# Message stage of the first graph layer: PSUM layout of the per-window node sums, and filler matmuls that keep the TensorE clock up

A Trainium2 kernel in raw Bass, reviewed for correctness before it was run.

## The reference

~~~python
import numpy as np
import jax
import jax.numpy as jnp
def _softmax(x, axis=-1):
    return jax.nn.softmax(x, axis=axis)
def _gelu(x):
    return jax.nn.gelu(x, approximate=True)
def _silu(x):
    return jax.nn.silu(x)
def _sigmoid(x):
    return jax.nn.sigmoid(x)
def _layernorm(x, axis=-1, eps=1e-05):
    m = jnp.mean(x, axis=axis, keepdims=True)
    v = jnp.var(x, axis=axis, keepdims=True)
    return (x - m) / jnp.sqrt(v + eps)
def _scatter_add(tgt, idx, src, axis=0):
    return tgt.at[idx].add(src)
def _segment_sum(src, seg, n):
    return jax.ops.segment_sum(src, seg, n)
kernel_name = 'mk_gnn_resnorm_d2_gnn_r8_6b9563'
def setup_inputs(seed: int=0):
    np.random.seed(seed)
    _w = jnp.asarray
    def _rec_inputs():
        import jax
        import jax.numpy as jnp
        _gk = jax.random.key(seed)
        x = -0.0001006 + 1 * jax.random.normal(jax.random.fold_in(_gk, 1), (6250, 96), jnp.float32)
        _s = jax.random.randint(jax.random.fold_in(_gk, 2), (100000,), 0, 6250, jnp.int32)
        _d = jax.random.randint(jax.random.fold_in(_gk, 3), (100000,), 0, 6250, jnp.int32)
        _loop = jnp.arange(6250, dtype=jnp.int32)
        src = jnp.concatenate([_s, _d, _loop])
        dst = jnp.concatenate([_d, _s, _loop])
        _o = jnp.argsort(dst, stable=True)
        src = src[_o]
        dst = dst[_o]
        edge_attr_4 = 0.000714719 + 1.00021 * jax.random.normal(jax.random.fold_in(_gk, 11), (206250, 4), jnp.float32)
        return (x, src, dst, edge_attr_4)
    x, src, dst, edge_attr_4 = _rec_inputs()
    def _L0_gnn_setup():
        import jax, jax.numpy as jnp
        import numpy as np
        EPS = 1e-05
        def _mlp(h, W, b, gamma, beta):
            h = jax.nn.relu(h @ W + b)
            mu = jnp.mean(h, axis=0)
            var = jnp.mean(jnp.square(h - mu), axis=0)
            return gamma * (h - mu) * jax.lax.rsqrt(var + EPS) + beta
        key = jax.random.key(seed)
        ks = jax.random.split(key, 10)
        N, E, C_in, C_out, E_dim = (6250, 100000, 96, 96, 4)
        x = jax.random.normal(ks[0], (N, C_in), dtype=jnp.float32)
        edge_index = jax.random.randint(ks[1], (2, E), 0, N, dtype=jnp.int64)
        edge_attr = jax.random.normal(ks[2], (E, E_dim), dtype=jnp.float32)
        s = lambda fan_in: 1.0 / np.sqrt(fan_in)
        W_node = jax.random.uniform(ks[3], (C_in, C_out), jnp.float32, -s(C_in), s(C_in))
        b_node = jnp.zeros((C_out,), jnp.float32)
        g_node = jnp.ones((C_out,), jnp.float32)
        beta_node = jnp.zeros((C_out,), jnp.float32)
        W_edge = jax.random.uniform(ks[4], (E_dim, C_out), jnp.float32, -s(E_dim), s(E_dim))
        b_edge = jnp.zeros((C_out,), jnp.float32)
        g_edge = jnp.ones((C_out,), jnp.float32)
        beta_edge = jnp.zeros((C_out,), jnp.float32)
        M_in = 2 * C_in + C_out
        W_msg = jax.random.uniform(ks[5], (M_in, C_out), jnp.float32, -s(M_in), s(M_in))
        b_msg = jnp.zeros((C_out,), jnp.float32)
        g_msg = jnp.ones((C_out,), jnp.float32)
        beta_msg = jnp.zeros((C_out,), jnp.float32)
        return dict(x=x, edge_index=edge_index, edge_attr=edge_attr, W_node=W_node, b_node=b_node, g_node=g_node, beta_node=beta_node, W_edge=W_edge, b_edge=b_edge, g_edge=g_edge, beta_edge=beta_edge, W_msg=W_msg, b_msg=b_msg, g_msg=g_msg, beta_msg=beta_msg)
    _L0_gnn_all = _L0_gnn_setup()
    _L0_gnn_in = {k: v for k, v in _L0_gnn_all.items() if k in ('W_node', 'b_node', 'g_node', 'beta_node', 'W_edge', 'b_edge', 'g_edge', 'beta_edge', 'W_msg', 'b_msg', 'g_msg', 'beta_msg')}
    del _L0_gnn_all
    def _L1_gnn_setup():
        import jax, jax.numpy as jnp
        import numpy as np
        N_NODES = 6250
        N_EDGES = 100000
        DIM = 96
        HEADS = 4
        LAYERS = 3
        NEG_SLOPE = 0.2
        def _gat_layer(x, src, dst, W, a_src, a_dst, b):
            N = x.shape[0]
            H, C = a_src.shape
            h = (x @ W).reshape(N, H, C)
            alpha_s = jnp.einsum('nhc,hc->nh', h, a_src)
            alpha_d = jnp.einsum('nhc,hc->nh', h, a_dst)
            e = jax.nn.leaky_relu(alpha_s[src] + alpha_d[dst], NEG_SLOPE)
            m = jax.ops.segment_max(e, dst, num_segments=N)
            m = jnp.where(jnp.isfinite(m), m, 0.0)
            ex = jnp.exp(e - m[dst])
            den = jax.ops.segment_sum(ex, dst, num_segments=N)
            alpha = ex / (den[dst] + 1e-16)
            msg = h[src] * alpha[:, :, None]
            out = jax.ops.segment_sum(msg, dst, num_segments=N)
            return out.reshape(N, H * C) + b
        key = jax.random.key(seed)
        ks = jax.random.split(key, 6)
        C = DIM // HEADS
        x = jax.random.normal(ks[0], (N_NODES, DIM), dtype=jnp.float32)
        edge_index = jax.random.randint(ks[1], (2, N_EDGES), 0, N_NODES, dtype=jnp.int32)
        W = jax.random.normal(ks[2], (LAYERS, DIM, DIM), dtype=jnp.float32) * (1.0 / np.sqrt(DIM))
        att_src = jax.random.normal(ks[3], (LAYERS, HEADS, C), dtype=jnp.float32) * (1.0 / np.sqrt(C))
        att_dst = jax.random.normal(ks[4], (LAYERS, HEADS, C), dtype=jnp.float32) * (1.0 / np.sqrt(C))
        bias = jnp.zeros((LAYERS, DIM), dtype=jnp.float32)
        return {'x': x, 'edge_index': edge_index, 'W': W, 'att_src': att_src, 'att_dst': att_dst, 'bias': bias}
    _L1_gnn_all = _L1_gnn_setup()
    _L1_gnn_in = {k: v for k, v in _L1_gnn_all.items() if k in ('W', 'att_src', 'att_dst', 'bias')}
    del _L1_gnn_all
    return {'x': x, 'src': src, 'dst': dst, 'edge_attr_4': edge_attr_4, 'L0_gnn_W_node': _L0_gnn_in['W_node'], 'L0_gnn_b_node': _L0_gnn_in['b_node'], 'L0_gnn_g_node': _L0_gnn_in['g_node'], 'L0_gnn_beta_node': _L0_gnn_in['beta_node'], 'L0_gnn_W_edge': _L0_gnn_in['W_edge'], 'L0_gnn_b_edge': _L0_gnn_in['b_edge'], 'L0_gnn_g_edge': _L0_gnn_in['g_edge'], 'L0_gnn_beta_edge': _L0_gnn_in['beta_edge'], 'L0_gnn_W_msg': _L0_gnn_in['W_msg'], 'L0_gnn_b_msg': _L0_gnn_in['b_msg'], 'L0_gnn_g_msg': _L0_gnn_in['g_msg'], 'L0_gnn_beta_msg': _L0_gnn_in['beta_msg'], 'L1_gnn_W': _L1_gnn_in['W'], 'L1_gnn_att_src': _L1_gnn_in['att_src'], 'L1_gnn_att_dst': _L1_gnn_in['att_dst'], 'L1_gnn_bias': _L1_gnn_in['bias']}
def reference(x, src, dst, edge_attr_4, L0_gnn_W_node, L0_gnn_b_node, L0_gnn_g_node, L0_gnn_beta_node, L0_gnn_W_edge, L0_gnn_b_edge, L0_gnn_g_edge, L0_gnn_beta_edge, L0_gnn_W_msg, L0_gnn_b_msg, L0_gnn_g_msg, L0_gnn_beta_msg, L1_gnn_W, L1_gnn_att_src, L1_gnn_att_dst, L1_gnn_bias):
    import jax
    import jax.numpy as jnp
    def _L0_gnn_ref(x, edge_index, edge_attr, W_node, b_node, g_node, beta_node, W_edge, b_edge, g_edge, beta_edge, W_msg, b_msg, g_msg, beta_msg):
        import jax, jax.numpy as jnp
        import numpy as np
        EPS = 1e-05
        def _mlp(h, W, b, gamma, beta):
            h = jax.nn.relu(h @ W + b)
            mu = jnp.mean(h, axis=0)
            var = jnp.mean(jnp.square(h - mu), axis=0)
            return gamma * (h - mu) * jax.lax.rsqrt(var + EPS) + beta
        node_feat = _mlp(x, W_node, b_node, g_node, beta_node)
        edge_feat = _mlp(edge_attr, W_edge, b_edge, g_edge, beta_edge)
        row, col = (edge_index[0], edge_index[1])
        message = jnp.concatenate([x[row], x[col], edge_feat], axis=1)
        message = _mlp(message, W_msg, b_msg, g_msg, beta_msg)
        agg = jax.ops.segment_sum(message, col, num_segments=node_feat.shape[0])
        return agg + node_feat
    def _L1_gnn_ref(x, edge_index, W, att_src, att_dst, bias):
        import jax, jax.numpy as jnp
        import numpy as np
        N_NODES = 6250
        N_EDGES = 100000
        DIM = 96
        HEADS = 4
        LAYERS = 3
        NEG_SLOPE = 0.2
        def _gat_layer(x, src, dst, W, a_src, a_dst, b):
            N = x.shape[0]
            H, C = a_src.shape
            h = (x @ W).reshape(N, H, C)
            alpha_s = jnp.einsum('nhc,hc->nh', h, a_src)
            alpha_d = jnp.einsum('nhc,hc->nh', h, a_dst)
            e = jax.nn.leaky_relu(alpha_s[src] + alpha_d[dst], NEG_SLOPE)
            m = jax.ops.segment_max(e, dst, num_segments=N)
            m = jnp.where(jnp.isfinite(m), m, 0.0)
            ex = jnp.exp(e - m[dst])
            den = jax.ops.segment_sum(ex, dst, num_segments=N)
            alpha = ex / (den[dst] + 1e-16)
            msg = h[src] * alpha[:, :, None]
            out = jax.ops.segment_sum(msg, dst, num_segments=N)
            return out.reshape(N, H * C) + b
        src = edge_index[0]
        dst = edge_index[1]
        for l in range(W.shape[0]):
            x = jax.nn.relu(_gat_layer(x, src, dst, W[l], att_src[l], att_dst[l], bias[l]))
        return x
    edge_index = jnp.stack([src, dst])
    x = _layernorm(x + _L0_gnn_ref(x, edge_index, edge_attr_4, L0_gnn_W_node, L0_gnn_b_node, L0_gnn_g_node, L0_gnn_beta_node, L0_gnn_W_edge, L0_gnn_b_edge, L0_gnn_g_edge, L0_gnn_beta_edge, L0_gnn_W_msg, L0_gnn_b_msg, L0_gnn_g_msg, L0_gnn_beta_msg), axis=-1)
    x = _layernorm(x + _L1_gnn_ref(x, edge_index, L1_gnn_W, L1_gnn_att_src, L1_gnn_att_dst, L1_gnn_bias), axis=-1)
    return x
_drawn_inputs = setup_inputs
def setup_inputs(seed=0):
    import zlib
    import numpy as np
    out = dict(_drawn_inputs(seed))
    spreads = {'L0_gnn_b_node': (0.0, 0.8),
     'L0_gnn_g_node': (1.0, 0.6),
     'L0_gnn_beta_node': (0.0, 0.8),
     'L0_gnn_b_edge': (0.0, 0.1),
     'L0_gnn_g_edge': (1.0, 0.2),
     'L0_gnn_beta_edge': (0.0, 0.389),
     'L0_gnn_b_msg': (0.0, 0.1),
     'L0_gnn_g_msg': (1.0, 0.2),
     'L0_gnn_beta_msg': (0.0, 0.1),
     'L1_gnn_bias': (0.0, 0.1)}
    factors = {'L1_gnn_att_dst': 8.0}
    for name, (base, spread) in spreads.items():
        noise = np.random.default_rng([zlib.crc32(name.encode()), seed]).standard_normal(out[name].shape)
        drawn = base * np.exp(spread * noise) if base else spread * noise
        out[name] = jnp.asarray(drawn.astype(out[name].dtype))
    for name, factor in factors.items():
        out[name] = (out[name] * factor).astype(out[name].dtype)
    return out
~~~

## The kernel before

This version passed the check below.

Parts that the change does not touch are left out, as marked.

~~~python
from contextlib import ExitStack
import concourse.bass as bass
from concourse import mybir
ALU = mybir.AluOpType
ACT = mybir.ActivationFunctionType
AX = mybir.AxisListType
F32 = mybir.dt.float32
I32 = mybir.dt.int32
BF16 = mybir.dt.bfloat16
P = 128
N, E, D, DE = 6250, 206250, 96, 4
LAYERS, H = 3, 4
C = D // H
EPS = 1e-5
SLOPE = 0.2
GAIN = 1 / SLOPE - 1
TPG = 7
GE = P * TPG
NG = -(-E // GE)
EPAD = NG * GE
NT = -(-N // P)
NPAD = NT * P
RING = 8
RING_M = 32
TOLD_M = 16
IDX_M = 4
CHUNK = 8
CHUNKS_A_GROUP = 13
NC = -(-NG // CHUNK)
IW = CHUNK * TPG
LAG = 4
LAG_M = 28
PACE_M = RING_M + RING_M // 8
WA = 32
NWA = NPAD // WA
SPARE_A = 2
TW = D + 1 + H
WX = TW + H
MW = D + 1
ROW_A = D + 4
TBW = WA + 4
PARTS = [(0, 0), (1, 0), (2, 0), (0, 1), (1, 1), (0, 2)]
KE = len(PARTS) * DE
KD = KE + 2
DIGIT = 7
QUADS_A = [[("row", -4), ("row", -3), ("row", -2), ("row", -1)],
# ... lines 47 to 51 left out
QUADS_M = [[("ready", -1), ("ready", 0), ("ready", 1), ("slot_m", -1)],
# ... lines 53 to 56 left out
LISTW = 64
AT_A, AT_M = 0, 4 * len(QUADS_A)
TOP = EPAD
BACK, STEPS_AT = 4, 8
PAIRS = NG * NWA // 2 + 2
LIST = -(-PAIRS // P) * P
CH = 512
FULL = E // CH
SPAN = 8
SURE = 4
KG = -(-NG // P)
MASKED = -1e30
FLOOR = 1e20
PENALTY = 3e30
PADDED = 1e9
def gnn_kernel(nc, x, xT, src, dst, dstg, edgeT, Wn, bn, gn, betan, We, be, ge, betae,
               Wm, bm, gm, betam, Wl, WlT, att_src, att_dst, bias, out):
    with ExitStack() as ctx:
        def sb(name, shape, dt=F32):
            return ctx.enter_context(nc.sbuf_tensor(name, shape, dt))
        def dram(name, shape, dt=F32):
            return nc.dram_tensor(name, shape, dt).ap()
        names = []
        def sem(name):
            names.append(name)
            return ctx.enter_context(nc.semaphore(name))
# ... lines 83 to 101 left out
        XT = sb("XT", [D + 1, NPAD + WA])
# ... lines 103 to 114 left out
        ps = ctx.enter_context(nc.psum_tensor("ps", [P, 8, 512], F32))
# ... lines 116 to 127 left out
 cols=sb("cols", [D, 8]),
            We6=sb("sWe6", [KE, D]), We_b=sb("sWe_b", [KE, D], BF16), We_dst=sb("sWe_dst", [KD, P], BF16),
            WT=sb("sWT", [D, LAYERS, D]), att=sb("att", [D, LAYERS, 2 * H]),
# ... lines 131 to 145 left out
        SEG = EPAD * DE // P
# ... lines 147 to 152 left out
        DSEG = EPAD // P
# ... lines 154 to 167 left out
        FIELDS = ("q", "group", "base", "ready", "slot", "slot_m", "edges", "row", "table", "window", "shift", "node")
        of = {f: work[:, 5120 + 8 * k:5120 + 8 * k + STEPS_AT] for k, f in enumerate(FIELDS)}
        INTS = ("group", "ring", "ring_m", "base", "window", "table")
# ... lines 171 to 188 left out
        TB = 4
        NB = -(-NT // TB)
# ... lines 191 to 194 left out
        with nc.Block() as block:
# ... lines 196 to 265 left out
            def _(pe):
# ... lines 267 to 275 left out
                EARLY, LATER = NB - 5, NB - 3
# ... lines 277 to 310 left out
            def _(dve):
# ... lines 312 to 420 left out
                with dve.Fori(0, chunks) as c:
# ... lines 422 to 427 left out
                    OPS = 15
# ... lines 429 to 466 left out
                dve.tensor_copy(w_all[0:D, :, TW:WX], got_w[:, :, 1, :])
        shared = {f"gat{k}": sem(f"gat{k}") for k in range(TOLD_M)}
        shared |= {n: sem(n) for n in ("idx0", "idx1", "landed", "paced", "done", "freed")}
        cleared = [v for n, v in shared.items() if not n.startswith("gat")]
        def wait_positive(eng, counted, value, register):
            eng.reg_alu(register, value, 0, ALU.max)
# ... lines 473 to 502 left out
        def release(sp, g):
            _, (end,) = nc.values_load_multi_w_load_instructions(
                ends[0:1, bass.ds(g, 1)], engines=[sp.engine], min_val=1, max_val=NG * (NWA + 1),
                skip_runtime_bounds_check_because="every group has one step or more, and no more than the windows")
            wait_positive(sp, shared["done"], end, sp_wanted)
            sp.sem_inc(shared["freed"], 1)
        def keep_clock(pe, n):
            weights, moving = ident[:].bitcast(BF16)[:, 0:P], ident[:].bitcast(BF16).unsqueeze(1).broadcast_to([P, 2, 2 * P])
            for _ in range(n):
                pe.matmul(ps[:, 7, :].rearrange("p (b n) -> p b n", b=2), weights, moving, start=True, stop=True)
        def edge_block(quads, at_quads, table, width, emit, passes):
            s_idx = [emit.sems[f"idx{k}"] for k in range(2)]
            s_gat = [emit.sems[f"gat{k}"] for k in range(RING)]
            landed, paced, done, freed = (emit.sems[n] for n in ("landed", "paced", "done", "freed"))
            with nc.Block() as block:
                @block.sync
                def _(sp):
# ... lines 520 to 531 left out
                    SPAN_G = 2 * CHUNK
                    LOOPS = (NG - LAG - RING) // SPAN_G
# ... lines 534 to 580 left out
        TAIL = E - FULL * CH
        MACRO = FULL // SPAN
        REST = FULL - MACRO * SPAN
        e_in = work[0:KE, 0:SPAN * CH].bitcast(BF16).rearrange("p (b n) -> p b n", b=2)
        relu_u = work[0:D, 4704:4704 + 4 * CH].rearrange("p (b n) -> p b n", b=4)
        RING_END = RING_M * TPG * D
        estat = store[0:D, RING_END:RING_END + (FULL + 1) * 6].rearrange("p (n s) -> p n s", s=6)
        eq = work[:, 0:2 * TPG * WA].rearrange("p (s j n) -> p s j n", s=2, j=TPG)
        uT = work[:, 448:448 + 2 * GE].rearrange("p (s e) -> p s e", s=2)
        squares = work[:, 2240:2240 + TPG * D].rearrange("p (j c) -> p j c", j=TPG)
# ... lines 591 to 593 left out
        vsum = work[:, 4704:4704 + TPG * D].rearrange("p (j c) -> p j c", j=TPG)
        rr = work[:, 5376:5376 + 2 * TPG * MW].rearrange("p (s j c) -> p s j c", s=2, j=TPG)
        edges_in = work[0:KD, 6752:6752 + GE].bitcast(BF16).rearrange("p (s e) -> p s e", s=2)
        b_in = work[D:, 7648:7648 + 2 * D].rearrange("p (s c) -> p s c", s=2)
        inside = small[:, 44:44 + 2 * TPG].rearrange("p (s j) -> p s j", s=2)
        selects = select[:].rearrange("p b k -> p (b k)")
        HALVES = [(0, 4), (4, TPG)]
# ... lines 601 to 622 left out
        NODE_BANKS = [4, 5, 6, 0, 1, 2, 3]
# ... lines 624 to 626 left out
        with nc.Block() as block:
            @block.sync
            def _(sp):
# ... lines 630 to 653 left out
                def hand_over(k, half_turns):
                    sp.wait_ge(shared[f"gat{k}"], half_turns * (16 * TPG) + 16 * TPG)
                    sp.sem_inc(shared["landed"], TPG)
                for g in range(LAG_M):
                    hand_over(g % TOLD_M, g // TOLD_M)
                    if g % CHUNK == CHUNK - 1:
                        load_indices(g // CHUNK + IDX_M, g // CHUNK)
                LOOPS = (NG - LAG_M - RING_M) // RING_M
                with sp.Fori(0, LOOPS) as i:
                    for u in range(RING_M):
                        k = LAG_M + u
                        hand_over(k % TOLD_M, i * (RING_M // TOLD_M) + k // TOLD_M)
                        if k % CHUNK == CHUNK - 1:
                            load_indices(i * IDX_M + k // CHUNK + IDX_M, k // CHUNK % IDX_M)
                        release(sp, i * RING_M + u)
                for g in range(LAG_M + LOOPS * RING_M, NG):
                    hand_over(g % TOLD_M, g // TOLD_M)
                    if g % CHUNK == CHUNK - 1 and g // CHUNK + IDX_M < NC:
                        load_indices(g // CHUNK + IDX_M, g // CHUNK % IDX_M)
                    if g - LAG_M + RING_M < NG:
                        release(sp, g - LAG_M)
            @block.gpsimd
            def _(pool):
                def gather(g, k, turn):
                    if k % CHUNK == 0:
                        pool.wait_ge(s_midx[k // CHUNK], turn * 16 + 16)
                    if not (isinstance(turn, int) and turn == 0 and k < TOLD_M):
                        pool.wait_ge(shared[f"gat{k % TOLD_M}"], (turn * (RING_M // TOLD_M) + k // TOLD_M) * (16 * TPG))
                        pool.sem_inc(shared["paced"], 1)
                    for j in range(TPG):
                        at = k % CHUNK * TPG + j
                        pool.indirect_dma_start(store[:, (k * TPG + j) * D:(k * TPG + j + 1) * D], None, table_m,
                                                bass.IndirectOffsetOnAxis(ap=idx[:, k // CHUNK, at:at + 1], axis=0)).then_inc(shared[f"gat{k % TOLD_M}"], 16)
                pool.wait_ge(s_tab, 16)
                for g in range(RING_M):
                    if g == 8:
                        pool.wait_ge(s_parts, 16 * (len(PARTS) + 2))
                    if g == 12:
                        pool.wait_ge(s_tab_b, 16 * 2)
                    if g > 3:
                        pool.wait_ge(s_u, CHUNKS_A_GROUP * (g - 3))
                    gather(g, g, 0)
                def gather_later(i, k):
                    pool.wait_ge(shared["freed"], i * RING_M + (k - (RING_M - 1)))
                    pool.wait_ge(m_sems["u_ready"], i * PACE_M + (k + k // 8 + 1 - PACE_M))
                    gather(None, k, i)
                with pool.Fori(1, NG // RING_M) as i:
                    for k in range(RING_M):
                        gather_later(i, k)
                for k in range(NG % RING_M):
                    gather_later(NG // RING_M, k)
            @block.tensor
            def _(pe):
                s = m_sems
                def chunk(b, j, k, n=CH):
                    pe.matmul(bank(k % 4, D, n), wt["We_dst"][0:KE, 0:D], e_in[:, b, j * CH:j * CH + n],
                              start=True, stop=True).then_inc(s_u, 1)
                def node_product(b):
                    for t in tiles[b]:
                        last = pe.matmul(ps[:, node_bank(b), (t - tiles[b][0]) * D:(t - tiles[b][0] + 1) * D], XT[:, t * P:(t + 1) * P],
                                         node_fix[:], start=True, stop=True)
                    last.then_inc(s_node, 1)
                pe.wait_ge(s_nodes, 9)
                pe.matmul(ps[0:D + 1, 6, 0:D], lift_n[:], ident[0:D, 0:D], start=True, stop=True).then_inc(s_nfix, 1)
                for b in range(2):
                    pe.wait_ge(s_ein[b], 16)
                    for j in range(SPAN):
                        k = b * SPAN + j
                        if k >= 4:
                            pe.wait_ge(s_ru, k - 3)
                        chunk(b, j, k)
                with pe.Fori(1, MACRO // 2) as i:
                    for b in range(2):
                        pe.wait_ge(s_ein[b], 16 * i + 16)
                        for j in range(SPAN):
                            pe.wait_ge(s_ru, 2 * SPAN * i + (b * SPAN + j - 3))
                            chunk(b, j, j)
                pe.wait_ge(s_ein[0], 16 * (MACRO // 2) + 16)
                for j in range(REST + 1):
                    k = MACRO * SPAN + j
                    pe.wait_ge(s_ru, k - 3)
                    chunk(0, j, k, CH if j < REST else TAIL)
                pe.wait_ge(s_nfix, 2)
                for b in range(len(NODE_BANKS)):
                    if b == 3:
                        pe.wait_ge(s_ru, FULL + 1)
                    node_product(b)
                pe.wait_ge(s_ew, 7)
                pe.matmul(ps[:, 7, 0:D], lift[:], wt["W3"][:], start=True, stop=False)
                pe.matmul(ps[:, 7, 0:D], ones[0:1, 0:P], rowsb[0:1, 2, :], start=False, stop=True).then_inc(s_c1, 1)
                for b in range(len(NODE_BANKS), NB):
                    pe.wait_ge(s_node_added, b + 1 - len(NODE_BANKS))
                    node_product(b)
                pe.wait_ge(s_node_added, NB)
                pe.wait_ge(s_weights_m, 1)
                def edge_product(q, par):
                    pe.wait_ge(s_edges[par], q * 8 + (16 - 8 * par))
                    if not (isinstance(q, int) and q < 2):
                        pe.wait_ge(s["ut_ready"], q - 1)
                        pe.wait_ge(s["eqt_ready"], q - 1)
                    for half in range(2):
                        last = pe.matmul(bank(2 * par + half, P, GE // 2), wt["We_dst"][:],
                                         edges_in[:, par, half * (GE // 2):(half + 1) * (GE // 2)], start=True, stop=True)
                    last.then_inc(s["u_ready"], 1)
                def message_product(k, par):
                    pe.wait_ge(s["eqt_ready"], k + 1)
                    pe.wait_ge(s["ut_ready"], k + 1)
                    pe.wait_ge(s["win_ready"], k + 1)
                    if not (isinstance(k, int) and k == 0):
                        pe.wait_ge(s["v_ready"], k)
                    both_parts = uT[:, par].rearrange("p (e j) -> p j e", j=TPG)
                    for half, (j0, j1) in enumerate(HALVES):
                        for j in range(j0, j1):
                            last = pe.matmul(ps[:, 4 + half, (j - j0) * D:(j - j0 + 1) * D], both_parts[:, j, :], weights[:, par],
                                             start=True, stop=True)
                        last.then_inc(s["pre_ready"], 1)
                def node_sums(k, par):
                    pe.wait_ge(s["rr_ready"], k + 1)
                    if not (isinstance(k, int) and k < 2):
                        pe.wait_ge(shared["done"], k - 1)
                    for j in range(TPG):
                        last = pe.matmul(ps[0:MW, 6 + par, 0:WA], rr[:, par, j, :], eq[:, par, j, :], start=(j == 0), stop=(j == TPG - 1))
                    last.then_inc(s["s_ready"], 1)
                def step(q, par, live, at):
                    if live(0):
                        edge_product(q, par)
                    if live(1):
                        message_product(q - 1, (par - 1) % 2)
                    if live(2):
                        node_sums(q - 2, (par - 2) % 2)
                take_pairs(pe, QUADS_M, AT_M, (), step)
            @block.scalar
            def _(act):
                s = m_sems
                def chunk(k, n=CH):
                    nc.scalar.activation(relu_u[:, k % 4, 0:n], bank(k % 4, D, n), ACT.Relu,
                                         bias=cols[:, 3:4]).then_inc(s_ru, 1)
                act.wait_ge(s_nodes, 3)
                nc.scalar.activation(small[0:D, 43:44], small[0:D, 43:44], ACT.Sqrt).then_inc(s_nodes, 1)
                act.preload_act_table(ACT.Exp)
                for k in range(8):
                    act.wait_ge(s_u, k + 1)
                    if k >= 4:
                        act.wait_ge(s_st, k - 3)
                    chunk(k)
                with act.Fori(1, FULL // 8) as i:
                    for j in range(8):
                        act.wait_ge(s_u, 8 * i + j + 1)
                        act.wait_ge(s_st, 8 * i + (j - 3))
                        chunk(j)
                for k in range(FULL // 8 * 8, FULL + 1):
                    act.wait_ge(s_u, k + 1)
                    act.wait_ge(s_st, k - 3)
                    chunk(k, CH if k < FULL else TAIL)
                act.wait_ge(s_ew, 3)
                nc.scalar.activation(small[0:D, 32:34], small[0:D, 34:36], ACT.Sqrt).then_inc(s_sq, 1)
                act.preload_act_table(ACT.Exp)
                def load_edges(par, column):
                    act.dma_start(edges_in[:, par, :], edge_parts[:, bass.ds(column, GE)]).then_inc(s_edges[par], 16)
                def load_b(par, node):
                    act.dma_start(b_in[:, par, :], table_b[bass.ds(node, WA), :]).then_inc(s_bin[par], 16)
                act.wait_ge(s_tab_b, 16 * 2)
                first = listed(act, QUADS_M, AT_M, (4,), 0)
                for par in range(2):
                    load_edges(par, first["edges", par])
                    load_b(par, first["node", par])
                def edge_relu(q, par):
                    act.wait_ge(s["u_ready"], q + 1)
                    if not (isinstance(q, int) and q < 2):
                        act.wait_ge(s["pre_ready"], 2 * q - 2)
                    nc.scalar.activation(uT[0:D, par].rearrange("p (b n) -> p b n", b=2), ps[0:D, 2 * par:2 * par + 2, 0:GE // 2], ACT.Relu,
                                         bias=cols[:, 3:4]).then_inc(s["ut_ready"], 1)
                def square(k, par):
                    act.wait_ge(s["rr_ready"], k + 1)
                    if not (isinstance(k, int) and k == 0):
                        act.wait_ge(s["squares_added"], k)
                    nc.scalar.activation(squares, rr[:, par, :, 0:D], ACT.Square).then_inc(s["squares_ready"], 1)
                def step(q, par, live, at):
                    if live(0):
                        edge_relu(q, par)
                    if live(-2):
                        load_edges(par, at("edges", -2))
                    if live(1):
                        square(q - 1, (par - 1) % 2)
                    if live(-2):
                        act.wait_ge(s["win_ready"], q + 1)
                        load_b(par, at("node", -2))
                take_pairs(act, QUADS_M, AT_M, (3,), step, last_apart=True)
            @block.vector
            def _(dve):
                s = m_sems
                dve.memset(xn[:, NT - 1, :], 0.0).then_inc(s_xmem, 1)
                for b in range(NB):
                    m = min(512, N - b * 512)
                    last = dve.bn_stats(lnst[0:D, b, :], nfT[:, b * 512:b * 512 + m])
                last.then_inc(s_nodes, 1)
                dve.wait_ge(s_nodes, 1)
                dve.bn_aggr(small[0:D, 42:44], lnst[0:D, 0:NB, :].rearrange("p n s -> p (n s)")).then_inc(s_nodes, 1)
                dve.wait_ge(s_nodes, 2)
                dve.tensor_scalar(small[0:D, 43:44], small[0:D, 43:44], EPS, None, ALU.add).then_inc(s_nodes, 1)
                dve.wait_ge(s_nodes, 4)
                dve.reciprocal(small[0:D, 43:44], small[0:D, 43:44]).then_inc(s_nodes, 1)
                dve.wait_ge(s_nodes, 5)
                dve.tensor_tensor(small[0:D, 43:44], small[0:D, 43:44], cols[:, 1:2], ALU.mult).then_inc(s_nodes, 1)
                dve.wait_ge(s_nodes, 6)
                dve.tensor_tensor(small[0:D, 42:43], small[0:D, 42:43], small[0:D, 43:44], ALU.mult).then_inc(s_nodes, 1)
                dve.tensor_scalar(lift_n[:, 0:D], ident[0:D, 0:D], small[0:D, 43:44], None, ALU.mult).then_inc(s_nodes, 1)
                dve.wait_ge(s_nodes, 7)
                dve.tensor_tensor(lift_n[:, D:D + 1], cols[:, 2:3], small[0:D, 42:43], ALU.subtract).then_inc(s_nodes, 1)
                dve.wait_ge(s_nfix, 1)
                dve.tensor_copy(node_fix[:], ps[0:D + 1, 6, 0:D]).then_inc(s_nfix, 1)
                with dve.Fori(0, FULL // 4) as i:
                    for j in range(4):
                        dve.wait_ge(s_ru, 4 * i + j + 1)
                        dve.bn_stats(estat[:, bass.ds(4 * i + j, 1), :].rearrange("p n s -> p (n s)"), relu_u[:, j, :]).then_inc(s_st, 1)
                for k in range(FULL // 4 * 4, FULL + 1):
                    dve.wait_ge(s_ru, k + 1)
                    n = CH if k < FULL else TAIL
                    dve.bn_stats(estat[:, k, :], relu_u[:, k % 4, 0:n]).then_inc(s_st, 1)
                dve.wait_ge(s_st, FULL + 1)
                dve.bn_aggr(small[0:D, 36:38], estat.rearrange("p n s -> p (n s)")).then_inc(s_ew, 1)
                dve.wait_ge(s_ew, 1)
                dve.tensor_scalar(small[0:D, 34:36], small[0:D, 36:38], EPS, None, ALU.add).then_inc(s_ew, 2)
                dve.wait_ge(s_sq, 1)
                dve.reciprocal(small[0:D, 38:39], small[0:D, 33:34]).then_inc(s_ew, 1)
                dve.wait_ge(s_ew, 4)
                dve.tensor_tensor(small[0:D, 39:40], small[0:D, 38:39], cols[:, 4:5], ALU.mult).then_inc(s_ew, 1)
                dve.wait_ge(s_ew, 5)
                dve.tensor_scalar(small[0:D, 40:41], small[0:D, 36:37], small[0:D, 39:40], -1.0, ALU.mult, ALU.mult).then_inc(s_ew, 1)
                dve.wait_ge(s_ew, 6)
                dve.tensor_scalar(lift[:, D:], ones[0:D, 0:WA], small[0:D, 40:41], cols[:, 5:6], ALU.mult, ALU.add).then_inc(s_ew, 1)
                for par in range(2):
                    dve.tensor_scalar(weights[0:D, par], wt["W3"][:], small[0:D, 39:40], None, ALU.mult)
                dve.memset(rr[:, :, :, D:MW], 1.0)
                dve.memset(square_sums, 0.0)
                dve.wait_ge(s_c1, 1)
                dve.tensor_copy(bias_b, ps[D:, 7, 0:D]).then_inc(s_weights_m, 1)
                dve.wait_ge(s_xin, 16 * 2)
                for b, ts in enumerate(tiles):
                    dve.wait_ge(s_node, b + 1)
                    a = xn[:, ts[0]:ts[-1] + 1, :]
                    dve.tensor_tensor(a, a, ps[:, node_bank(b), 0:len(ts) * D].rearrange("p (t c) -> p t c", c=D),
                                      ALU.add).then_inc(s_node_added, 1)
                dve.memset(XT[:], 0.0).then_inc(s_clear, 1)
                dve.wait_ge(s_weights_m, 1)
                def accumulate(k, par, at):
                    dve.wait_ge(s["s_ready"], k + 1)
                    if isinstance(k, int) and k == 0:
                        dve.wait_ge(s_clear, 1)
                    else:
                        dve.wait_ge(shared["done"], k)
                    sums = acc_m[:, bass.ds(at("node", 2), WA)]
                    dve.tensor_tensor(sums, sums, ps[0:MW, 6 + par, 0:WA], ALU.add).then_inc(shared["done"], 1)
                def add_squares(k, par):
                    dve.wait_ge(s["squares_ready"], k + 1)
                    if not (isinstance(k, int) and k == 0):
                        dve.wait_ge(s["squares_added"], k)
                    dve.tensor_tensor(square_sums, square_sums, squares, ALU.add).then_inc(s["squares_added"], 1)
                def match_turned(q, par, at):
                    dve.wait_ge(s["u_ready"], q + 1)
                    if not (isinstance(q, int) and q < 2):
                        dve.wait_ge(s["pre_ready"], 2 * q - 2)
                    dve.tensor_scalar(uT[D:, par].rearrange("p (b n) -> p b n", b=2), ps[D:, 2 * par:2 * par + 2, 0:GE // 2],
                                      base_w[D:, bass.ds(at("window", 0), 1)], pshift[D:, bass.ds(at("shift", 0), 1)],
                                      ALU.subtract, ALU.is_equal).then_inc(s["eqt_ready"], 1)
                    dve.wait_ge(s_bin[par], q * 8 + (16 - 8 * par))
                    dve.tensor_tensor(weights[D:, par], b_in[:, par], bias_b, ALU.add).then_inc(s["win_ready"], 1)
                def match(q, par, at):
                    d = dstf[:, bass.ds(at("ready", 0), TPG)]
                    dve.scalar_tensor_tensor(eq[:, par], d.unsqueeze(2).broadcast_to([P, TPG, WA]), base_w[:, bass.ds(at("window", 0), 1)],
                                             iota[:, bass.ds(at("shift", 0), WA)].unsqueeze(1).broadcast_to([P, TPG, WA]),
                                             ALU.subtract, ALU.is_equal).then_inc(s["eq_ready"], 1)
                    dve.wait_ge(s["eq_ready"], q + 1)
                    dve.tensor_reduce(inside[:, par], eq[:, par], AX.X, ALU.add).then_inc(s["inside_ready"], 1)
                def add_source(k, par, at):
                    wait_positive(dve, shared["landed"], at("ready", 1), dve_wanted)
                    if not (isinstance(k, int) and k == 0):
                        dve.wait_ge(s["rr_ready"], k)
                    for half, (j0, j1) in enumerate(HALVES):
                        dve.wait_ge(s["pre_ready"], 2 * k + half + 1)
                        ins = dve.tensor_tensor(
                            vsum[:, j0:j1, :],
                            ps[:, 4 + half, 0:(j1 - j0) * D].rearrange("p (j c) -> p j c", c=D),
                            message_rows(at("slot_m", 1))[:, j0:j1, :], ALU.add)
                    ins.then_inc(s["v_ready"], 1)
                    dve.wait_ge(s["v_ready"], k + 1)
                    dve.wait_ge(s["inside_ready"], k + 1)
                    if not (isinstance(k, int) and k < 2):
                        dve.wait_ge(s["squares_ready"], k - 1)
                    dve.scalar_tensor_tensor(rr[:, par, :, 0:D], vsum, 0.0, inside[:, par].unsqueeze(2).broadcast_to([P, TPG, D]),
                                             ALU.max, ALU.mult).then_inc(s["rr_ready"], 1)
                def step(q, par, live, at):
                    if live(0):
                        match_turned(q, par, at)
                    if live(1):
                        add_source(q - 1, (par - 1) % 2, at)
                    if live(2):
                        add_squares(q - 2, (par - 2) % 2)
                    if live(2):
                        accumulate(q - 2, (par - 2) % 2, at)
                    if live(0):
                        match(q, par, at)
                take_pairs(dve, QUADS_M, AT_M, (0, 1, 2), step)
        s_asked = sem("s_asked")
        s_rooted = sem("s_rooted")
        s_xt = sem("s_xt")
        s_d3 = sem("s_d3")
        s_add = sem("s_add")
        s_ones = sem("s_ones")
        NEGMAX, BASE, LOGIT = D + 1, D + 2, D + 3
        acc = big.rearrange("p (w c) -> p w c", c=ROW_A)
        stage = work[:, 0:NT * WX].rearrange("p (t c) -> p t c", c=WX)
        folded = store[:, 0:RING * TPG * TW][:, 0:NT * D].rearrange("p (t c) -> p t c", c=D)
        rden = sb("rden", [P, NWA])
        masked = work[:, 0:2 * GE].rearrange("p (s j h n) -> p s j h n", s=2, j=TPG, h=H)
        prob = work[:, 2 * GE:4 * GE].rearrange("p (s j e) -> p s j e", s=2, j=TPG)
        probT = work[:, 4 * GE:6 * GE].rearrange("p (s j e) -> p s j e", s=2, j=TPG)
        logit = work[:, 6 * GE:8 * GE].rearrange("p (s n) -> p s n", s=2)
        ne = work[:, 8 * GE:8 * GE + TPG * WA].rearrange("p (j n) -> p j n", j=TPG)
        pen = work[:, 8 * GE + 224:8 * GE + 224 + TPG * WA].rearrange("p (j n) -> p j n", j=TPG)
        part_sums = work[:, 8 * GE + 448:8 * GE + 448 + 4 * (D + 1)].rearrange("p (s k c) -> p s k c", s=2, k=2)
        locmax, alone, shift = (small[:, 48 + 2 * k:50 + 2 * k] for k in range(3))
        neg, fall, keep, both = (small[:, 8 + 4 * k:12 + 4 * k].rearrange("p (s k) -> p s k", s=2) for k in range(4))
        cur = small[:, 24:32].rearrange("p (s k) -> p s k", s=2)
        a_sems = {n: sem(n) for n in (
            "ne_ready", "pen_ready", "a_ready", "t_ready", "both_ready", "alone_ready", "positive_ready", "max_ready", "neg_ready",
            "high_ready", "fall_ready", "shift_ready", "saved", "p_ready", "pt_ready", "pts_ready", "o_ready", "parted", "turned")}
        def pair_of(row, column):
            return big[:, bass.ds(row, 2 * ROW_A)].rearrange("p (k c) -> p k c", k=2)[:, :, column]
        class Attention:
            sems = shared
            vector_quads, scalar_quads, tensor_quads = (0, 1, 2), (3, 4), (5,)
            steps_told, lead, paced_from = a_sems["t_ready"], 1, 2
            cleared_within = ()
            @staticmethod
            def tensor_first(pe):
                pass
            @staticmethod
            def vector_first(dve):
                pass
            @staticmethod
            def vector(dve):
                s = a_sems
                def accumulate(k, par, at):
                    dve.wait_ge(s["parted"], k + 1)
                    for v in range(2):
                        a = big[:, bass.ds(at("row", 4) + v * ROW_A, D + 1)]
                        last = dve.scalar_tensor_tensor(a, a, keep[:, par, v:v + 1], part_sums[:, par, v, :], ALU.mult, ALU.add)
                    last.then_inc(shared["done"], 1)
                def maximum(k, par, at):
                    dve.wait_ge(s["positive_ready"], k + 1)
                    dve.sem_inc(s["turned"], 1)
                    dve.tensor_tensor_reduce(out=logit[:, par], in0=logit[:, par],
                                             in1=ps[:, 2 * par:2 * par + 2, :].rearrange("p b n -> p (b n)")[:, 0:GE],
                                             scale=SLOPE, scalar=3 * MASKED, op0=ALU.add, op1=ALU.max,
                                             accum_out=locmax[:, par:par + 1]).then_inc(s["max_ready"], 1)
                def mismatch(q, par, at):
                    wait_positive(dve, shared["landed"], at("ready", 0), dve_wanted)
                    if isinstance(q, int) and q == 1:
                        dve.wait_ge(s["a_ready"], 1)
                    d = dstf[:, bass.ds(at("ready", 0), TPG)].unsqueeze(2).broadcast_to([P, TPG, WA])
                    dve.scalar_tensor_tensor(ne, d, big[:, bass.ds(at("row", 0) + BASE, 1)],
                                             selects[:, bass.ds(at("table", 0), WA)].unsqueeze(1).broadcast_to([P, TPG, WA]),
                                             ALU.subtract, ALU.not_equal).then_inc(s["ne_ready"], 1)
                def mask(q, par, at):
                    dve.wait_ge(s["ne_ready"], q + 1)
                    dve.tensor_scalar(pen, ne, MASKED, None, ALU.mult).then_inc(s["pen_ready"], 1)
                    dve.wait_ge(s["pen_ready"], q + 1)
                    source = rows_of(at("slot", 0))[:, :, D + 1:D + 1 + H].unsqueeze(3).broadcast_to([P, TPG, H, WA])
                    dve.tensor_tensor(masked[:, par], pen.unsqueeze(2).broadcast_to([P, TPG, H, WA]), source, ALU.add).then_inc(s["a_ready"], 1)
                def running(k, par, at):
                    old = pair_of(at("row", 2), NEGMAX)
                    dve.wait_ge(s["max_ready"], k + 1)
# ... lines 1027 to 1036 left out
                def step(q, par, live, at):
# ... lines 1038 to 1042 left out
                    if live(4):
                        if not live(0):
                            dve.wait_ge(shared["done"], q - 4)
                        accumulate(q - 4, (par - 4) % 2, at)
                    if live(0):
# ... lines 1048 to 1050 left out
            def scalar(act):
# ... lines 1052 to 1063 left out
                def exponentials(k, par, at):
                    act.wait_ge(s["shift_ready"], k + 1)
                    if not (isinstance(k, int) and k < 2):
                        act.wait_ge(shared["done"], k - 1)
                    nc.scalar.activation(prob[:, par].rearrange("p j e -> p (j e)"), logit[:, par], ACT.Exp,
                                         bias=shift[:, par:par + 1]).then_inc(s["p_ready"], 1)
# ... lines 1070 to 1099 left out
            def tensor(pe):
# ... lines 1101 to 1116 left out
                def weighted_sums(k, par, at):
                    pe.wait_ge(s["pts_ready"], k + 1)
                    if not (isinstance(k, int) and k < 2):
                        pe.wait_ge(shared["done"], k - 1)
                    for j in range(TPG):
                        last = pe.matmul(ps[:, 6, P * par:P * par + D + 1], probT[:, par, j, :],
# ... lines 1123 to 1125 left out
                def step(q, par, live, at):
                    if live(3):
                        turn_probs(q - 3, (par - 3) % 2, at)
                    if live(1):
                        turn_mask(q - 1, (par - 1) % 2, at)
                    keep_clock(pe, 3)
                    if live(3):
                        weighted_sums(q - 3, (par - 3) % 2, at)
                    keep_clock(pe, 11)
                return step
        QUARTERS = P // WA
        CHUNKED = 3
        chunks = [list(range(b, min(NB, b + CHUNKED))) for b in range(0, NB, CHUNKED)]
        NCH = len(chunks)
# ... lines 1140 to 1151 left out
        LOGIT_PARTS = [(0, span(NCH - 3)[1], chunks[NCH - 3][-1] + 1), (span(NCH - 3)[1], NT, NB)]
# ... lines 1153 to 1409 left out
        OUTS = sum((span(c)[0] < min(span(c)[1], NT - 1)) + (span(c)[1] == NT) for c in range(NCH))
# ... lines 1411 to 1481 left out
_RENAME = dict(
# ... lines 1483 to 1486 left out
_ORDER = ["x", "xT", "src", "dst", "dstg", "edgeT", "Wn", "bn", "gn", "betan", "We", "be", "ge", "betae",
          "Wm", "bm", "gm", "betam", "Wl", "WlT", "att_src", "att_dst", "bias"]
def kernel(**inputs):
# ... lines 1490 to 1507 left out
    for name in _ORDER:
        a = _np.ascontiguousarray(given[name])
        arrays[f"in_{name}_dram"] = a
        args.append(nc.dram_tensor(f"in_{name}_dram", a.shape, _mybir.dt.from_np(a.dtype), kind="ExternalInput").ap())
    args.append(nc.dram_tensor("out_0_dram", (N, D), _mybir.dt.float32, kind="ExternalOutput").ap())
# ... lines 1513 to 1516 left out
~~~

## The change

The message loop of the first layer leaves TensorE idle for part of every step, so its clock can fall back to the cold rate. The change adds twenty filler matmuls per step through `keep_clock`, as the attention layers already do, spread around the message products and the node sums. The filler needs PSUM bank 7 as a scratch target, so the two alternating node-sum accumulators, formerly in banks 6 and 7, move together into bank 6 at columns 0 to 31 and 64 to 95. The arithmetic and the semaphore protocol stay as they were.

~~~diff
--- before.py
+++ after.py
@@ -771,17 +771,20 @@
                     pe.wait_ge(s["rr_ready"], k + 1)
                     if not (isinstance(k, int) and k < 2):
                         pe.wait_ge(shared["done"], k - 1)
                     for j in range(TPG):
-                        last = pe.matmul(ps[0:MW, 6 + par, 0:WA], rr[:, par, j, :], eq[:, par, j, :], start=(j == 0), stop=(j == TPG - 1))
+                        last = pe.matmul(ps[0:MW, 6, 2 * WA * par:2 * WA * par + WA], rr[:, par, j, :], eq[:, par, j, :], start=(j == 0), stop=(j == TPG - 1))
                     last.then_inc(s["s_ready"], 1)
                 def step(q, par, live, at):
                     if live(0):
                         edge_product(q, par)
+                    keep_clock(pe, 5)
                     if live(1):
                         message_product(q - 1, (par - 1) % 2)
+                    keep_clock(pe, 5)
                     if live(2):
                         node_sums(q - 2, (par - 2) % 2)
+                    keep_clock(pe, 10)
                 take_pairs(pe, QUADS_M, AT_M, (), step)
             @block.scalar
             def _(act):
                 s = m_sems
@@ -902,9 +905,9 @@
                         dve.wait_ge(s_clear, 1)
                     else:
                         dve.wait_ge(shared["done"], k)
                     sums = acc_m[:, bass.ds(at("node", 2), WA)]
-                    dve.tensor_tensor(sums, sums, ps[0:MW, 6 + par, 0:WA], ALU.add).then_inc(shared["done"], 1)
+                    dve.tensor_tensor(sums, sums, ps[0:MW, 6, 2 * WA * par:2 * WA * par + WA], ALU.add).then_inc(shared["done"], 1)
                 def add_squares(k, par):
                     dve.wait_ge(s["squares_ready"], k + 1)
                     if not (isinstance(k, int) and k == 0):
                         dve.wait_ge(s["squares_added"], k)
~~~

## The check

The check is the build for the chip, then a run in the instruction-level simulator with its race detector on. The run must end, and the outputs must be finite and agree with the reference within bounds. The ways it can end:

A. it passes
B. a data race: two accesses to the same memory (SBUF, PSUM or DRAM) that nothing orders, a PSUM bank conflict among them
C. a semaphore race: a wait that different increments can meet, or an increment or clear that is not ordered with a wait and can change what the wait sees
D. deadlock or hang: instructions wait on each other for ever, whether the build finds the cycle, the simulator stops, or the run times out
E. NaN or inf turns up in an output or on the way
F. wrong values: finite, but they differ from the reference by more than the check allows
G. a read of memory that was never written or still holds another tile's data, or an access out of bounds
H. the build refuses the kernel: no space, an operand or instruction that the hardware rules do not allow, or a check of the builder such as low-precision accumulation
I. the chip stops the program with an error

## The review, before the run

**Bank 7, the new scratch target.** `keep_clock` writes all of `ps[:, 7, :]`. The other use of bank 7 shown in this block is the `lift` product, copied out by `dve.tensor_copy(bias_b, ps[D:, 7, 0:D]).then_inc(s_weights_m, 1)`. PE executes `pe.wait_ge(s_weights_m, 1)` before `take_pairs`, so that read is ordered first. `NODE_BANKS` omits 7, edge products use banks 0 to 3, and message products use 4 and 5. Nothing shown reads the filler. Safe.

**Filler operands.** `ident` viewed as bf16 is 128 x 256, and the repeated view gives 512 moving columns, exactly one bank. An fp32 1.0 splits into the bf16 values 0.0 and 1.0, so the values are finite. Attention already uses the same call. No write to `ident` is visible in this block. Safe.

**Semaphores.** The filler has no `then_inc` and no wait. `s_ready`, `done`, `rr_ready`, `u_ready` and `pre_ready` keep their counts on every trip, including the prologue and epilogue. No new wait exists, so no new cycle.

**Bytes of the node sums.** Parity 0 uses columns 0:32 and parity 1 uses 64:96. Writer and reader were changed to the same expression. Reuse of one parity is ordered: `pe.wait_ge(shared["done"], k - 1)` means that `accumulate(k-2)` has finished. Byte for byte there is no overlap.

**Accumulation bits.** `start=(j == 0)` now clears the written-bits of all of bank 6, including the other parity's columns. TensorE runs groups one after another, the other parity's group is already closed, and data are not cleared. Filler between groups goes to bank 7. The sums stay right.

**Bank 6, PE write against DVE read.** This deserves the least trust. Before, `6 + par` put consecutive steps in different banks, so a wait two steps back was enough. Now `node_sums(k)` and `accumulate(k-1)` touch the same bank and the same partitions 0 to 96. The Trainium skill's PSUM page says that two engines in one bank and 32-partition quadrant collide even at disjoint columns, and that guarding must be by bank and quadrant.

What orders the two? `node_sums(k)` waits for `rr_ready >= k+1` and `done >= k-1`. The second covers `accumulate(k-2)` only. The first comes from `add_source(k)`, which DVE runs in step q = k+1. In that same step DVE runs `add_source(q - 1)`, then `add_squares(q - 2)`, then `accumulate(q - 2)`, so `accumulate(k-1)` comes after the signal that PE waits for.

With k = 5, PE needs `rr_ready >= 6` and `done >= 4`. DVE raises `rr_ready` to 6 in step 6 and only afterwards runs `accumulate(4)`, which raises `done` to 5. PE may write columns 64:96 of bank 6 while DVE reads columns 0:32.

Earlier PE waits do not help. `message_product(k+1)` needs `eqt_ready`, `win_ready` and `ut_ready` at k+2 and `v_ready` at k+1. The DVE signals among these also precede `accumulate(k-1)`. `edge_product(k+2)` waits at k+1 counts, which are older still. The missing guard is `done >= k` from step 1 on.

The filler and the message product probably delay PE until the short DVE read is over. That is timing, not order. A detector working on semaphore order at bank grain reports it; one working on exact bytes, or on actual overlap in time, may not.

**Precedent.** Attention also puts both parities in bank 6 with a `done >= k-1` wait. There the reader appears to go through `part_sums` and `parted`, and `pts_ready` may supply the missing order, but those lines are not shown. It does not close this case, where DVE reads PSUM directly in `accumulate`. The other PSUM uses shown in the message block are disciplined by bank or by quadrant; for example ACT takes partitions 0:96 and DVE 96: of the same banks.

**Build.** Output slices start at partition 0, are 4-byte aligned and stay inside one bank. No objection.

Chances: A 0.34, B 0.58, C 0.01, D 0.02, E 0.01, F 0.01, G 0.01, H 0.01, I 0.01.

Forecast: B

## The result

The version failed with a data race.

~~~text
PsumBankConflict: PSUM bank conflict (core 0): PE WRITE(ps) and the earlier DVE READ(ps) both use PSUM bank 6, partitions 0-31, and nothing orders them: the earlier instruction is DVE instruction #621 and engine PE is only synchronized with DVE instructions through #619. Two engines may not access one 2048-byte PSUM bank within the same 32-partition quadrant at the same time, reads included and whether or not their bytes overlap (here partitions 0-96 on DVE and 0-96 on PE): the bank is one single-ported RAM per partition and the hardware does not arbitrate. On trn2 the NEFF runs to completion and NRT reports TRAINIUM_NC_ERROR_TYPE_PSUM_COLLISION (NRT_EXEC_COMPLETED_WITH_ERR, code 1004), a colliding read can return corrupted data and a colliding Activation or DVE write is mostly dropped; measured for every pairing of a PE write, an Activation read or write and a DVE read or write in one block, clean across quadrants and across banks. Order the two with a semaphore wait, or put them on different banks. (neuron-cc's scheduler fences such pairs, in a pass concourse does not run; Tile serializes the accesses to each PSUM bank.)
Prior Instruction I-4815 : DVE TensorTensor out=[dt.float32@XT_set:R[DVE_tmp_4818][[6304, 97], [1, 32]]] in=[dt.float32@XT_set:R[DVE_tmp_4818][[6304, 97], [1, 32]], dt.float32@ps_set+3072:[[4096, 97], [1, 32]]] op=AluOpType.add  update:S[done]++1
Current Instruction I-3797 :  PE Matmult wait:S[rr_ready]>=2 out=[dt.float32@ps_set+3136:[[4096, 97], [1, 32]]] in=[dt.float32@work_set+224:[[8008, 128], [1, 32]], dt.float32@work_set+6055:[[8008, 128], [1, 97]]] start_tensor_calc=True stop_tensor_calc=False tile_size=(128, 128) tile_position=(0, 0) 
~~~

## The repair

A later version passed the same check. Against the failing version:

~~~diff
--- before.py
+++ after.py
@@ -763,22 +763,22 @@
                         pe.wait_ge(s["v_ready"], k)
                     both_parts = uT[:, par].rearrange("p (e j) -> p j e", j=TPG)
                     for half, (j0, j1) in enumerate(HALVES):
                         for j in range(j0, j1):
                             last = pe.matmul(ps[:, 4 + half, (j - j0) * D:(j - j0 + 1) * D], both_parts[:, j, :], weights[:, par],
                                              start=True, stop=True)
                         last.then_inc(s["pre_ready"], 1)
                 def node_sums(k, par):
                     pe.wait_ge(s["rr_ready"], k + 1)
-                    if not (isinstance(k, int) and k < 2):
-                        pe.wait_ge(shared["done"], k - 1)
+                    if not (isinstance(k, int) and k == 0):
+                        pe.wait_ge(shared["done"], k)
                     for j in range(TPG):
-                        last = pe.matmul(ps[0:MW, 6, 2 * WA * par:2 * WA * par + WA], rr[:, par, j, :], eq[:, par, j, :], start=(j == 0), stop=(j == TPG - 1))
+                        last = pe.matmul(ps[0:MW, 6, 0:WA], rr[:, par, j, :], eq[:, par, j, :], start=(j == 0), stop=(j == TPG - 1))
                     last.then_inc(s["s_ready"], 1)
                 def step(q, par, live, at):
                     if live(0):
                         edge_product(q, par)
                     keep_clock(pe, 5)
                     if live(1):
                         message_product(q - 1, (par - 1) % 2)
                     keep_clock(pe, 5)
                     if live(2):
@@ -900,19 +900,19 @@
                 dve.memset(XT[:], 0.0).then_inc(s_clear, 1)
                 dve.wait_ge(s_weights_m, 1)
                 def accumulate(k, par, at):
                     dve.wait_ge(s["s_ready"], k + 1)
                     if isinstance(k, int) and k == 0:
                         dve.wait_ge(s_clear, 1)
                     else:
                         dve.wait_ge(shared["done"], k)
                     sums = acc_m[:, bass.ds(at("node", 2), WA)]
-                    dve.tensor_tensor(sums, sums, ps[0:MW, 6, 2 * WA * par:2 * WA * par + WA], ALU.add).then_inc(shared["done"], 1)
+                    dve.tensor_tensor(sums, sums, ps[0:MW, 6, 0:WA], ALU.add).then_inc(shared["done"], 1)
                 def add_squares(k, par):
                     dve.wait_ge(s["squares_ready"], k + 1)
                     if not (isinstance(k, int) and k == 0):
                         dve.wait_ge(s["squares_added"], k)
                     dve.tensor_tensor(square_sums, square_sums, squares, ALU.add).then_inc(s["squares_added"], 1)
                 def match_turned(q, par, at):
                     dve.wait_ge(s["u_ready"], q + 1)
                     if not (isinstance(q, int) and q < 2):
                         dve.wait_ge(s["pre_ready"], 2 * q - 2)
~~~

## Which parts matter

Each of these was run through the same check:

- only the part of the repair at lines 772 to 775 (from `if not (isinstance(k, int) and k < 2):`) of the failing version: gave wrong values ("output 0 (6250, 96): relative error 9.676e-01 (under 2e-2 is asked for); farthest at (1612, 5): 6.493183612823486 for -2.43121075630188")
- only the part of the repair at lines 909 to 909 (from `dve.tensor_tensor(sums, sums, ps[0:MW, 6, 2 * WA * par:2 * WA * par + `) of the failing version: failed with a data race, as before

## Why

The change puts both parities of the node sums in one PSUM bank and keeps a guard sized for two banks.

Before, `ps[0:MW, 6 + par, 0:WA]` sent successive steps to banks 6 and 7. A bank was written again only two steps later, so `pe.wait_ge(shared["done"], k - 1)`, which covers `accumulate(k-2)`, was enough. After the change, TensorE and VectorE both use `ps[0:MW, 6, 2 * WA * par:2 * WA * par + WA]`. Now `node_sums(k)` and `accumulate(k-1)` meet in bank 6 on partitions 0 to 96. Their columns are disjoint, but they share the bank and every quadrant.

The message can be counted out:

- The PE instruction waits for `rr_ready` at 2. The wait is `k + 1`, so this is `node_sums(1)`. Its output starts at 3136 = 6 × 512 + 64, which is bank 6, parity 1. `start_tensor_calc=True` marks j = 0.
- The DVE instruction reads from 3072, which is bank 6, column 0, parity 0. Only `accumulate(0)` can precede `node_sums(1)` on that parity, since `accumulate(2)` needs `s_ready` at 3.

In DVE step 2 the order is `add_source(1)`, `add_squares(0)`, `accumulate(0)`. The last instruction of `add_source(1)` raises `rr_ready` to 2, and that is all PE waits for. At k = 1 the condition `k < 2` drops the `done` wait altogether. From k = 2 the wait exists but is one short.

PE's earlier waits add nothing. `message_product(2)` needs `eqt_ready` and `win_ready` at 3 and `v_ready` at 2, and DVE raises all of these before `rr_ready` reaches 2. The tool's numbers fit: #619 would be the `rr` write, #620 the squares and #621 the accumulation. The numbering rule itself is not shown.

**The repair.** The wait becomes `pe.wait_ge(shared["done"], k)`, skipped only at k = 0. `done` at k means that `accumulate(0)` to `accumulate(k-1)` have all finished, so no VectorE read of bank 6 is open when `node_sums(k)` writes. This is a real ordering, not a way around the checker. It adds no cycle: `accumulate(k-1)` needs `node_sums(k-1)`, which PE issues a step earlier, and the repaired version passed.

**The runs of parts.** The first part alone, the new wait with PE's column change, got past the race and gave wrong values. PE then wrote columns 0:32 on every step while VectorE still read 64:96 on odd steps. Nothing in the message loop writes those columns. They probably held finite leftovers: bank 6 is in `NODE_BANKS`, and a node product of four tiles fills 384 columns. The second part alone, VectorE's column change, left the race as before.

Within the first part, the wait must be the cure, since the column change leaves both accesses in bank 6. Moving both sides to `0:WA` only drops the second column range, which the stricter wait makes unnecessary; the two column edits must go together. Changing the wait alone and keeping both ranges should also pass (not run).

The `keep_clock` calls stay in the repaired version, so they are not the fault. They are only why bank 7 was given up.

The evidence does not settle whether the two accesses would overlap in time, nor what the stricter wait costs in speed.

## On a chip

Yes, if the two accesses overlap in time: the Trainium skill's page "PSUM — Partial Sum Buffer" reports a collision for a TensorE write against a VectorE read in one bank and quadrant even at disjoint columns, with status 1004 and in most cases some wrong data for the reader, which here could spoil the node sums. Whether the message product and the five filler matmuls between it and `node_sums` would always give VectorE time to finish is not shown, and nothing in the code guarantees it.

## The review in hindsight

The review was right. The deciding step was to place the signal within VectorE's step: "`accumulate(k-1)` comes after the signal that PE waits for". It then checked that PE's other waits add no later point, and named the guard the repair uses: "The missing guard is `done >= k` from step 1 on."

It worked the numbers at k = 5, in the steady state. The first conflicting pair is `node_sums(1)` against `accumulate(0)`, where the prologue condition `k < 2` emits no `done` wait at all. Starting from the smallest k would have shown the fault in its barest form.

The chance left on a pass rested on the detector perhaps working on exact bytes or on overlap in time. The tool message shows that it works per bank and quadrant and by semaphore order.

## What to carry to other kernels

When a double-buffered PSUM region is folded from two banks into one, recount every reuse wait: disjoint columns, unlike disjoint banks, do not separate the writer of step k from the reader of step k-1. The guard has to cover all earlier accesses by other engines to the bank on the same quadrants, including the first steps, where a prologue condition may omit the wait. A semaphore raised earlier in the reader's own step does not cover a read that comes later in that step. When columns move too, change writer and reader together, or wrong values can remain once the race is gone.
